# A change to a kernel

A Trainium2 kernel in Tile for eight cores. Each change is traced through the code before it is run; then its result is given, and at the end why.

## The inputs

From the reference program:

~~~python
kernel_name = 'mk_conv_preact_d2_conv_nchw384_ef7619'
~~~

The reference program's inputs, by name, type and shape, before any split over the cores:

~~~text
x: bfloat16 [8, 384, 32, 32]
L0_conv_ln_w: bfloat16 [384]
L0_conv_ln_b: bfloat16 [384]
L0_conv_in_proj_w: bfloat16 [1536, 384]
L0_conv_conv_w: bfloat16 [768, 3]
L0_conv_conv_b: bfloat16 [768]
L0_conv_x_proj_w: bfloat16 [56, 768]
L0_conv_dt_proj_w: bfloat16 [768, 24]
L0_conv_dt_proj_b: bfloat16 [768]
L0_conv_A_log: bfloat16 [768, 16]
L0_conv_D: bfloat16 [768]
L0_conv_out_proj_w: bfloat16 [384, 768]
L0_conv_mlp_w1: bfloat16 [1536, 384]
L0_conv_mlp_b1: bfloat16 [1536]
L0_conv_mlp_w2: bfloat16 [384, 1536]
L0_conv_mlp_b2: bfloat16 [384]
L1_conv_gate_w: bfloat16 [384, 4]
L1_conv_gate_b: bfloat16 [4]
L1_conv_w1: bfloat16 [4, 384, 384]
L1_conv_b1: bfloat16 [4, 384]
L1_conv_w2: bfloat16 [4, 384, 384]
L1_conv_b2: bfloat16 [4, 384]
~~~

## The kernel

This version passes the check below. Parts that the changes do not touch are left out, as marked.

~~~python
from contextlib import ExitStack
import ml_dtypes
import numpy as np
import concourse.bass as bass
from concourse import mybir
from concourse.libnrt import PhysicalAddress, get_dma_mask_from_physical, logical_to_physical_core_id
F32 = mybir.dt.float32
BF = mybir.dt.bfloat16
AF = mybir.ActivationFunctionType
ALU = mybir.AluOpType
AX = mybir.AxisListType
ET = mybir.EngineType
P = 128
CT = 3
DB = 6
NS = 16
HT = 12
L = 1024
TC = 512
NB = TC // P
SEGS = ((0, 0, 512), (1, 0, 256), (1, 256, 256))
def input_shard_spec():
    return {"x": (("core_a", "core_b", "hbm"), None, None, None)}
def kernel(tc, ins, outs):
    nc = tc.nc
    out = outs[0]
    with ExitStack() as es:
        es.enter_context(nc.allow_low_precision(reason="bf16 operands"))
        es.enter_context(nc.allow_non_contiguous_dma(reason="small parameter loads"))
        K = Kern(tc, ins, out, es)
        with tc.manual_schedule(engines={ET.PE, ET.Activation, ET.DVE, ET.Pool, ET.SP}):
            K.run()
class Kern:
    ZR = NB * NS * P
    def __init__(self, tc, ins, out, es):
        self.tc, self.nc, self.ins, self.out, self.es = tc, tc.nc, ins, out, es
        self.cp = es.enter_context(tc.tile_pool(name="cp", bufs=1))
        self.ps = es.enter_context(tc.tile_pool(name="ps", bufs=1, space=bass.MemoryType.PSUM))
        self.scanning, self.phase = False, None
        self.dram = es.enter_context(tc.tile_pool(name="dr", bufs=1, space=bass.MemoryType.DRAM))
    def c(self, shape, dt, name, tag=None, bufs=1):
        return self.cp.tile(shape, dt, name=name, tag=tag or name, bufs=bufs)
    def open_banks(self, scanning):
        if self.phase is not None:
            self.phase.close()
        self.phase = self.es.enter_context(ExitStack())
        self.scanning = scanning
        self.pb = self.phase.enter_context(
            self.tc.tile_pool(name="pb%d" % int(scanning) + ("a" if self.turn is None else "b"), bufs=1,
                              space=bass.MemoryType.PSUM)
        )
        self.turn = -1
    turn = None
    def g(self, dt=F32, tag="g"):
        n = 512 if dt == F32 else 1024
        if tag == "g":
            return self.ps.tile([P, n], dt, name="psg", tag="g", bufs=3)
        if tag == "y":
            return self.pb.tile([P, n], dt, name="psy", tag="y", bufs=1)
        if self.scanning:
            return self.pb.tile([P, 2 * n], dt, name="psb", tag="b", bufs=2)
        return self.pb.tile([P, n], dt, name="psb", tag="b", bufs=4)
    def nb(self):
        self.turn = (self.turn + 1) % 7
        return self.g(tag="gb"[self.turn % 2] if self.turn < 6 else "b")
    def act(self, out, in_, func, bias=0.0, scale=1.0):
        return self.nc.scalar.activation(out, in_, func, bias=bias, scale=scale)
    def warm(self, n):
        ps = self.nb()
        for _ in range(n):
            self.nc.tensor.matmul(
                ps[:].rearrange("p (a b) -> p a b", a=4), lhsT=self.ones[:],
                rhs=self.ones[:].unsqueeze(1).to_broadcast([P, 4, P]), start=True, stop=True,
            )
    def run(self):
        self.open_banks(False)
        self.load()
        self.params()
        sc, sh = self.groupnorm1()
        self.layernorm0(sc, sh)
        self.first_chunk(sc, sh)
        self.open_banks(True)
        self.scan_all()
        self.open_banks(False)
        self.tail()
    def load(self):
        nc, ins = self.nc, self.ins
        self.xt = self.c([P, CT, L], BF, "xt")
        xv = ins["x"][0].rearrange("(k p) h w -> p k (h w)", p=P)
        for k in range(CT):
            (nc.sync, nc.scalar, nc.sync)[k].dma_start(out=self.xt[:, k, :], in_=xv[:, k, :])
        nc.scalar.preload_act_table_set("natural_log_exp_and_others")
        grp = (np.arange(384)[:, None] // 12 == np.arange(384)[None, :] // 12)
        gt = nc.inline_tensor(np.ascontiguousarray(grp.astype(ml_dtypes.bfloat16)), name="grpmat")
        self.gmat = self.c([P, CT, 384], BF, "gmat")
        nc.scalar.dma_start(out=self.gmat[:], in_=gt[:, :].rearrange("(k p) c -> p k c", p=P))
        self.w_in = self.c([P, CT, HT * P], BF, "w_in", tag="w_in")
        wi = ins["L0_conv_in_proj_w"]
        nc.sync.dma_start_transpose(self.w_in[:, :, 0:DB * P], wi[0:DB * P, :])
        self.rows = self.c([64, P], BF, "rows")
        r = 0
        self.vec_at = {}
        for name, n in (
            ("L0_conv_ln_w", 3), ("L0_conv_ln_b", 3), ("L0_conv_conv_b", 6), ("L0_conv_dt_proj_b", 6),
            ("L0_conv_D", 6), ("L0_conv_mlp_b1", 12), ("L0_conv_mlp_b2", 3), ("L1_conv_b1", 12),
        ):
            src = ins[name]
            if len(src.shape) == 2:
                src = src.rearrange("e (k p) -> (e k) p", p=P)
            else:
                src = src.rearrange("(k p) -> k p", p=P)
            nc.sync.dma_start(out=self.rows[r:r + n, :], in_=src)
# ... lines 113 to 115 left out
        self.cw = self.c([P, DB, 3], BF, "cw")
        nc.gpsimd.dma_start(out=self.cw[:], in_=ins["L0_conv_conv_w"].rearrange("(j p) k -> p j k", p=P))
        self.nat_x = self.c([56, DB * P], BF, "nat_x", tag="hid", bufs=2)
        nc.gpsimd.dma_start(out=self.nat_x[:], in_=ins["L0_conv_x_proj_w"][:, :])
        self.nat_dt = self.c([P, DB, 24], BF, "nat_dt")
        nc.gpsimd.dma_start(out=self.nat_dt[:], in_=ins["L0_conv_dt_proj_w"].rearrange("(j p) r -> p j r", p=P))
        self.alog = self.c([P, DB, NS], BF, "alog")
        nc.gpsimd.dma_start(out=self.alog[:], in_=ins["L0_conv_A_log"].rearrange("(j p) n -> p j n", p=P))
        nc.sync.dma_start_transpose(self.w_in[:, :, DB * P:], wi[DB * P:, :])
    def late_loads(self):
        nc, ins = self.nc, self.ins
# ... lines 127 to 133 left out
        def small():
            nc.sync.dma_start(out=self.gw[:], in_=ins["L1_conv_gate_w"].rearrange("(k p) e -> p k e", p=P))
            nc.sync.dma_start(out=self.gb[:], in_=ins["L1_conv_gate_b"].rearrange("(a e) -> a e", a=1))
            nc.sync.dma_start(out=self.b2[:], in_=ins["L1_conv_b2"][:, :])
# ... lines 138 to 142 left out
    def zero_diag(self):
        nc = self.nc
        self.zd = self.dram.tile([P * (self.ZR + 1)], BF, name="zd")
        z = self.c([P, 2048], BF, "zeros", tag="hid", bufs=2)
        nc.gpsimd.memset(z[:], 0.0)
        full = self.zd[0:P * self.ZR].rearrange("(t b r) -> t b r", t=P, b=NB)
        nc.sync.dma_start(out=full, in_=z[:].unsqueeze(1).to_broadcast([P, NB, 2048]))
    def put_diag(self, half=0):
        diag = self.zd[:].rearrange("(t r) -> t r", r=self.ZR + 1)[:, 0:self.ZR]
        diag = diag.rearrange("t (m q) -> t m q", q=P)[:, half * 32:, 0]
        self.nc.sync.dma_start(out=diag, in_=self.bt[:, half:, :, :].rearrange("p h t n -> p (h t n)"))
    def get_diag(self, ch, half, parts=1):
        dg = self.c([P, NB, 8, P], BF, "dg", tag="dg", bufs=3)
        src = self.zd[0:P * self.ZR].rearrange("(t h b n q) -> t h b n q", t=P, h=2, b=NB, n=8)
        self.diag[ch, half] = dg
        m = NB // parts
        return [
            lambda i=i: self.nc.sync.dma_start(
                out=dg[:, i * m:(i + 1) * m, :, :], in_=src[:, half, i * m:(i + 1) * m, :, :]
            )
            for i in range(parts)
        ]
    def get_c(self, ch, half, parts=1):
        cb = self.c([P, 8, TC], BF, "cb", tag="cb", bufs=3)
        self.Cb[ch, half] = cb
        m = 8 // parts
        return [
            lambda i=i: self.nc.sync.dma_start(
                out=cb[:, i * m:(i + 1) * m, :],
                in_=self.cd[ch][half * 8 + i * m:half * 8 + (i + 1) * m, :].partition_broadcast(P),
            )
            for i in range(parts)
        ]
    def load_e1(self):
        self.w_e1 = self.c([P, CT, HT * P], BF, "w_e1", tag="w_in")
        self.nc.sync.dma_start_transpose(self.w_e1[:], self.ins["L1_conv_w1"].rearrange("e d c -> (e d) c"))
    def params(self):
        nc = self.nc
        self.ones = self.c([P, P], BF, "ones")
        nc.gpsimd.memset(self.ones[:], 1.0)
        self.ident = self.c([P, P], BF, "ident")
        nc.gpsimd.affine_select(
            self.ident[:], self.ones[:], pattern=[[1, P]], compare_op=ALU.is_equal, fill=0.0,
            base=0, channel_multiplier=-1,
        )
        self.inv_c = self.c([P, P], BF, "inv_c")
        nc.gpsimd.memset(self.inv_c[:], 1.0 / P)
        self.eps = self.c([P, 1], F32, "eps")
        nc.gpsimd.memset(self.eps[:], 1e-5)
        self.w_x = self.c([P, DB, 64], BF, "w_x")
        nc.gpsimd.memset(self.w_x[:], 0.0)
        self.xtail = self.c([P, DB, 2], BF, "xtail")
        nc.gpsimd.memset(self.xtail[:], 0.0)
        self.st2 = self.c([P, CT, 4, 6], F32, "st2")
        self.e0 = self.c([P, DB, 2, NS], F32, "e0")
# ... lines 198 to 201 left out
        for t in self.dA:
            nc.gpsimd.memset(t[:, :, 0:1], 0.0)
        self.zero_diag()
        self.warm(8)
        self.st1 = self.c([P, CT, 2, 6], F32, "st1")
        for k in range(CT):
            for h in range(2):
                nc.vector.bn_stats(self.st1[:, k, h, :], self.xt[:, k, h * 512:(h + 1) * 512])
    def params2(self):
        nc = self.nc
        pv = self.g(BF)
        nc.tensor.transpose(pv[:, 0:self.nrows], self.rows[0:self.nrows, :], self.ident[0:self.nrows, 0:self.nrows])
        self.vec = self.c([P, 64], F32, "vec")
        nc.vector.tensor_copy(self.vec[:, 0:self.nrows], pv[:, 0:self.nrows])
        def col(name):
            r = self.vec_at[name]
            return lambda k: self.vec[:, r + k:r + k + 1]
        self.v = {n: col(n) for n in self.vec_at}
    def params3(self):
# ... lines 221 to 232 left out
        self.A = self.c([P, DB, NS], F32, "A")
        self.act(self.A[:], self.alog[:], AF.Exp)
        nc.gpsimd.tensor_scalar(self.A[:], self.A[:], -1.0, None, op0=ALU.mult)
        self.dconv = self.c([P, DB, 3, P], BF, "dconv", tag="dconv")
        cwf = self.c([P, DB, 3], F32, "cwf")
        nc.gpsimd.tensor_copy(cwf[:], self.cw[:])
        nc.gpsimd.affine_select(
            self.dconv[:].rearrange("p j k q -> p (j k) q"),
            cwf[:].rearrange("p j k -> p (j k)").unsqueeze(2).to_broadcast([P, DB * 3, P]),
# ... lines 242 to 244 left out
        rD = self.vec_at["L0_conv_D"]
        nc.gpsimd.affine_select(
            self.dskip[:], self.vec[:, rD:rD + DB].unsqueeze(2).to_broadcast([P, DB, P]),
            pattern=[[0, DB], [1, P]], compare_op=ALU.is_equal, fill=0.0, base=0, channel_multiplier=-1,
        )
    def gn_affine(self, stats, nm):
# ... lines 251 to 261 left out
        for ko in range(CT):
            ks = [(k, i) for k in range(CT) if abs(k - ko) <= 1 for i in range(2)]
            for i, (k, part) in enumerate(ks):
                nc.tensor.matmul(
                    pg[:, ko * 2:ko * 2 + 2], lhsT=self.gmat[:, k, ko * P:(ko + 1) * P], rhs=mh[:, k, part, :],
                    start=(i == 0), stop=(i == len(ks) - 1),
                )
        gm = self.c([P, CT, 2], F32, nm + "gm")
        nc.vector.tensor_scalar(
            gm[:], pg[:, 0:CT * 2].rearrange("p (k s) -> p k s", s=2), 1.0 / 12.0, None, op0=ALU.mult
        )
        nc.vector.tensor_tensor(sq[:], gm[:, :, 0:1], gm[:, :, 0:1], op=ALU.mult)
# ... lines 274 to 276 left out
        sc = self.c([P, CT], F32, nm + "sc")
        self.act(sc[:], var[:], AF.Ln)
        self.act(sc[:], sc[:], AF.Exp, scale=-0.5)
        sh = self.c([P, CT], F32, nm + "sh")
        nc.vector.scalar_tensor_tensor(
# ... lines 282 to 284 left out
    def groupnorm1(self):
        r = self.gn_affine(self.st1, "g1")
        self.xn = self.c([P, CT, L], BF, "xn")
        return r
    def ln_norm(self, h, sc, sh):
        self.ln_scale(h, sc, sh)
        return self.ln_mean(h)
    def ln_scale(self, h, sc, sh):
        s = slice(h * 512, (h + 1) * 512)
        for k in range(CT):
            self.nc.vector.tensor_scalar(
                self.xn[:, k, s], self.xt[:, k, s], sc[:, k:k + 1], sh[:, k:k + 1], op0=ALU.mult, op1=ALU.add
            )
    def ln_mean(self, h):
        s = slice(h * 512, (h + 1) * 512)
        pm = self.g(tag="y")
        for k in range(CT):
            self.nc.tensor.matmul(pm[:], lhsT=self.inv_c[:], rhs=self.xn[:, k, s], start=(k == 0), stop=(k == 2))
        return pm
    def ln_center(self, h, k, pm, sq, pool):
# ... lines 305 to 308 left out
        )
        if pool is None:
            pass
        elif pool:
            self.nc.gpsimd.tensor_tensor(sq[k], d[:], d[:], op=ALU.mult)
        else:
            self.act(sq[k], d[:], AF.Square)
        return d
    def ln_var(self, sq, tag="y"):
        pe = self.g(tag=tag)
        for k in range(CT):
            self.nc.tensor.matmul(pe[:], lhsT=self.inv_c[:], rhs=sq[k], start=(k == 0), stop=(k == 2))
        return pe
    def ln_rstd(self, pe, v=None):
        if v is None:
            v = self.c([P, 512], F32, "lnv", tag="hid", bufs=2)[:]
        self.act(v, pe[:], AF.Ln, bias=self.eps[:], scale=1.0 / 3.0)
        rs = self.c([P, 512], BF, "lnr", tag="yg", bufs=6)
        self.act(rs[:], v, AF.Exp, scale=-0.5)
        return rs
    def ln_out(self, h, ds, rs, act=False):
        s = slice(h * 512, (h + 1) * 512)
        nc = self.nc
        for k in range(CT):
            nc.vector.tensor_tensor(ds[k][:], ds[k][:], rs[:], op=ALU.mult)
            w, b = self.v["L0_conv_ln_w"](k), self.v["L0_conv_ln_b"](k)
            if act:
                self.act(self.xn[:, k, s], ds[k][:], AF.Identity, bias=b, scale=w)
            else:
                nc.vector.tensor_scalar(self.xn[:, k, s], ds[k][:], w, b, op0=ALU.mult, op1=ALU.add)
    def layernorm0(self, sc, sh):
        sq = [self.h2[0][:, 0, :], self.h2[0][:, 1, :], self.h2[1][:, 0, :]]
        self.warm(8)
        pm = self.ln_norm(0, sc, sh)
        self.warm(6)
        ds = [self.ln_center(0, k, pm, sq, False) for k in range(CT)]
        pe = self.ln_var(sq)
        self.params2()
        self.params3()
        self.warm(9)
        rs = self.ln_rstd(pe, self.dA[4][:, 0, :])
        nc = self.nc
        nc.gpsimd.memset(self.dA[4][:, 0, 0:1], 0.0)
        self.ln_out(0, ds, rs)
    def first_chunk(self, sc, sh):
        nc = self.nc
        self.xc, self.dt, self.uT, self.diag, self.Cb, self.zs, self.cd, self.box, self.yg = ({} for _ in range(9))
        xms = []
        pss = [self.nb() for j in range(3)]
        for k in range(CT):
            for j in range(3):
# ... lines 360 to 363 left out
        for j in range(DB):
            if j < 3:
                ps = pss[j]
            else:
                ps = self.nb()
                self.mm3(ps, self.w_in, j * P, 0)
            xm = self.c([P, TC + 2], BF, "xm0", tag=("xm", "u")[j % 2], bufs=3)
            nc.gpsimd.tensor_copy(xm[:, 0:2], self.xtail[:, j, :])
            if j % 2:
                nc.vector.tensor_copy(xm[:, 2:TC + 2], ps[:])
            else:
                self.act(xm[:, 2:TC + 2], ps[:], AF.Copy)
            nc.gpsimd.tensor_copy(self.xtail[:, j, :], xm[:, TC:TC + 2])
            xms.append(xm)
        for j in range(DB):
            ps = self.nb()
            for k in range(3):
                nc.tensor.matmul(ps[:], lhsT=self.dconv[:, j, k, :], rhs=xms[j][:, k:k + TC], start=(k == 0), stop=(k == 2))
            xc = self.c([P, TC], BF, "xc", tag="xc", bufs=8)
            self.act(xc[:], ps[:], AF.Silu, bias=self.v["L0_conv_conv_b"](j))
            self.xc[0, j] = xc
        sq1 = self.c([P, CT, 512], BF, "xsq", tag="hid", bufs=2)
# ... lines 386 to 389 left out
        self.dbc_part(0, range(5, 6))
        ds1 = [self.ln_center(1, 0, pm1, sq1, None)]
        self.dbc_evac(0, nc.vector.tensor_copy)
        self.dt_part(0, 0)
        self.bt_part()
        self.dt_part(0, 1)
        self.bt_evac(nc.vector.tensor_copy, put=1)
        self.dt_evac(0, (0, 1))
        ds1 += [self.ln_center(1, k, pm1, sq1, None) for k in (1, 2)]
        cbs = self.get_c(0, 0, 2) + self.get_c(0, 1, 2)
        cbs[0]()
        dg = self.c([P, NB, 8, P], BF, "dg", tag="dg", bufs=3)
        self.diag[0, 0] = dg
        for i0 in (0, 4):
            for tb in range(NB):
                nc.gpsimd.affine_select(
                    dg[:, tb, i0:i0 + 4, :], self.bt[:, 0, tb, i0:i0 + 4].unsqueeze(2).to_broadcast([P, 4, P]),
                    pattern=[[0, 4], [1, P]], compare_op=ALU.is_equal, fill=0.0, base=0, channel_multiplier=-1,
                )
        self.u_unit(0, 0, nc.vector, pe=True)
        nc.scalar.preload_act_table_set("natural_log_exp_and_others")
        cbs[1]()
        self.get_diag(0, 1)[0]()
        self.late_c = cbs[2:]
        self.u_unit(0, 1, nc.vector)
        box = {}
        def squares():
            for k in range(CT):
                self.act(sq1[k], ds1[k][:], AF.Square)
        def var():
            box["pe"] = self.ln_var(sq1, "g")
        def rstd():
            box["rs"] = self.ln_rstd(box["pe"])
        self.ln1 = [squares, var, rstd, lambda: self.ln_out(1, ds1, box["rs"], act=True)]
    def dt_mm(self, ch, js):
        for j in js:
            self.dt_part(ch, j)
        self.dt_evac(ch, js)
    def dt_part(self, ch, j):
        ps = self.g()
        self.nc.tensor.matmul(ps[:], lhsT=self.w_dt[:, j * P:(j + 1) * P], rhs=self.dbc[0:24, :], start=True, stop=True)
        self.box["dt", j] = ps
    def dt_evac(self, ch, js):
        for j in js:
            dt = self.c([P, TC], BF, "dt", tag="dt", bufs=6)
            self.act(dt[:], self.box["dt", j][:], AF.Softplus, bias=self.v["L0_conv_dt_proj_b"](j))
            self.dt[ch, j] = dt
    def u_unit(self, ch, j, eng, pe=False):
        nc = self.nc
        u = self.c([P, TC + 2], BF, "u", tag="u", bufs=3)
        eng.tensor_tensor(u[:, 0:TC], self.dt[ch, j][:], self.xc[ch, j][:], op=ALU.mult)
        uT = self.c([P, NB, P], BF, "uT", tag="uT", bufs=6)
        if pe:
            pt = self.g(BF)
            for tb in range(NB):
                nc.tensor.transpose(pt[:, tb * P:(tb + 1) * P], u[:, tb * P:(tb + 1) * P], self.ident[:])
            nc.vector.tensor_copy(uT[:], pt[:, 0:NB * P].rearrange("p (t d) -> p t d", t=NB))
        else:
            nc.sync.dma_start_transpose(uT[:], u[:, 0:TC])
        self.uT[ch, j] = uT
    def dbc_unit(self, ch, evac):
        self.dbc_part(ch, range(DB))
        self.dbc_evac(ch, evac)
    def dbc_part(self, ch, js):
        if js[0] == 0:
            self.box["dbc"] = self.nb() if ch == 0 else self.g()
        for j in js:
            self.nc.tensor.matmul(
                self.box["dbc"][0:64, :], lhsT=self.w_x[:, j, :], rhs=self.xc[ch, j][:], start=(j == 0), stop=(j == DB - 1)
            )
    def dbc_evac(self, ch, evac):
        dbc = self.c([64, TC], BF, "dbc", tag="dbc", bufs=1)
        evac(dbc[:], self.box["dbc"][0:64, :])
        self.dbc = dbc
        cd = self.dram.tile([NS, TC], BF, name="cd%d" % ch)
        self.nc.sync.dma_start(out=cd[:, :], in_=dbc[48:64, :])
        self.cd[ch] = cd
    def bt_unit(self, ch, evac, put=0):
        self.bt_part()
        self.bt_evac(evac, put)
    def bt_part(self):
        pb = self.box["bt"] = self.g(BF)
        for tb in range(NB):
            self.nc.tensor.transpose(
                pb[:, tb * NS:(tb + 1) * NS], self.dbc[32:48, tb * P:(tb + 1) * P], self.ident[32:48, 32:48]
            )
    def bt_evac(self, evac, put=0):
        bt = self.c([P, 2, NB, 8], BF, "bt", tag="bt", bufs=1)
        evac(
            bt[:].rearrange("p h t n -> p t h n"),
            self.box["bt"][:, 0:NB * NS].rearrange("p (t h n) -> p t h n", t=NB, h=2),
        )
        self.bt = bt
        self.put_diag(put)
    def mm3(self, ps, w, col0, ch):
        for k in range(CT):
            self.nc.tensor.matmul(
                ps[:], lhsT=w[:, k, col0:col0 + P], rhs=self.xn[:, k, ch * TC:(ch + 1) * TC],
                start=(k == 0), stop=(k == CT - 1),
            )
    def z_part(self, ch, j):
        ps = self.box["z", j] = self.g()
        self.mm3(ps, self.w_in, (DB + j) * P, ch)
    def z_evac(self, ch, js):
        for j in js:
            zs = self.c([P, TC], BF, "zs", tag="zs", bufs=7)
            self.act(zs[:], self.box["z", j][:], AF.Silu)
            self.zs[ch, j] = zs
    def xm_part(self, ch, j):
        ps = self.box["xm", j] = self.g()
        self.mm3(ps, self.w_in, j * P, ch)
    def xm_evac(self, ch, js):
        for j in js:
            xm = self.c([P, TC + 2], BF, "xm", tag="xm", bufs=3)
            self.nc.gpsimd.tensor_copy(xm[:, 0:2], self.xtail[:, j, :])
            self.act(xm[:, 2:TC + 2], self.box["xm", j][:], AF.Copy)
            self.box["xms", j] = xm
    def conv_part(self, ch, j):
        ps = self.box["cv", j] = self.g()
        xm = self.box["xms", j]
        for k in range(3):
            self.nc.tensor.matmul(ps[:], lhsT=self.dconv[:, j, k, :], rhs=xm[:, k:k + TC], start=(k == 0), stop=(k == 2))
    def conv_evac(self, ch, js):
        for j in js:
            xc = self.c([P, TC], BF, "xc", tag="xc", bufs=8)
            self.act(xc[:], self.box["cv", j][:], AF.Silu, bias=self.v["L0_conv_conv_b"](j))
            self.xc[ch, j] = xc
    def plan(self):
        at, early = {}, {}
        nc = self.nc
        act_work = ("z_evac", "dt_evac", "xm_evac", "conv_evac", "dbc_evac", "bt_evac", "o_evac", "m1_evac",
                    "decay0_exp")
        def put(s, f, *a):
            if f.__name__ in act_work or f in (self.ln1[0], self.ln1[2], self.ln1[3]):
                early.setdefault(s // 2, []).append(lambda: f(*a))
            else:
                at.setdefault(s, []).append(lambda: f(*a))
        def group(s, part, evac, ch, js, lag=2, **kw):
            for i, j in enumerate(js):
                put(s + (i if lag else min(i, 1)), part, ch, j)
            put(s + len(js) - 1 + lag, evac, ch, js)
        A, B = (0, 1, 2), (3, 4, 5)
        copy = lambda o, i: self.act(o, i, AF.Copy)
        for s, u in zip((1, 4, 7, 10), self.ln1):
            put(s, u)
        put(1, self.late_c[0])
        put(3, self.late_c[1])
        for s, u in zip((12, 30, 40, 50, 66), self.late_loads()):
            put(s, u)
        group(12, self.z_part, self.z_evac, 0, A)
        for j in (2, 3, 4):
            put(17, self.dt_part, 0, j)
        put(20, self.dt_evac, 0, (2, 3, 4))
        put(20, self.dt_part, 0, 5)
        put(22, self.dt_evac, 0, (5,))
        for i, j in enumerate((2, 3, 4, 5)):
            put(22 + 3 * i, self.u_unit, 0, j, nc.gpsimd)
        group(30, self.xm_part, self.xm_evac, 1, A)
        group(35, self.z_part, self.z_evac, 0, B, 3)
        group(40, self.conv_part, self.conv_evac, 1, A, 0)
        group(46, self.xm_part, self.xm_evac, 1, B)
        group(51, self.z_part, self.z_evac, 1, A, 3)
        group(56, self.conv_part, self.conv_evac, 1, B, 0)
        put(62, self.dbc_part, 1, range(3)); put(63, self.dbc_part, 1, range(3, 6))
        put(65, self.dbc_evac, 1, copy)
        put(67, self.bt_part)
        put(68, self.bt_evac, copy)
        group(68, self.dt_part, self.dt_evac, 1, A)
        for i, j in enumerate(A):
            put(74 + 3 * i, self.u_unit, 1, j, nc.gpsimd)
            put(74 + 3 * i, self.decay0, j)
        def fetch(half, kind, i):
            if i == 0:
                self.box["f", kind] = (self.get_diag if kind == 0 else self.get_c)(1, half, 2)
            self.box["f", kind][i]()
        for s, half, kind, i in ((73, 0, 0, 0), (75, 0, 0, 1), (77, 0, 1, 0), (79, 0, 1, 1),
                                 (90, 1, 0, 0), (91, 1, 0, 1), (93, 1, 1, 0), (95, 1, 1, 1)):
            put(s, fetch, half, kind, i)
        put(82, self.decay0_exp, A)
        group(84, self.dt_part, self.dt_evac, 1, B)
        group(89, self.z_part, self.z_evac, 1, B, 3)
        for i, j in enumerate(B):
            put(90 + 3 * i, self.u_unit, 1, j, nc.gpsimd)
            put(90 + 3 * i, self.decay0, j)
        put(100, self.decay0_exp, B)
        for seg in (1, 2):
            for db in range(DB):
                put(96 + 48 * (seg - 1) + 8 * db - 7, self.inject, seg, db)
        put(99, self.load_e1)
        for k in range(CT):
            put(104 + 2 * k, self.o_part, 0, k, range(3))
            put(105 + 2 * k, self.o_part, 0, k, range(3, 6))
            put(107 + 2 * k, self.o_evac, 0, k)
        for i in range(2):
            group(112 + 12 * i, self.m1_part, self.m1_evac, 0, range(6 * i, 6 * i + 3))
            group(116 + 12 * i, self.m1_part, self.m1_evac, 0, range(6 * i + 3, 6 * i + 6), 0)
        for k in range(CT):
            for i in range(3):
                put(132 + 5 * k + i, self.m2_part, 0, k, range(4 * i, 4 * i + 4))
            put(136 + 5 * k, self.m2_fin, 0, k)
        for k in range(CT):
            put(152 + k, self.o_part, 1, k, range(6))
            put(154 + 2 * k, self.o_evac, 1, k)
        for h in range(6):
            put(161 + h // 2, self.m1_part, 1, h)
            put(164 + h // 3, self.m1_part, 1, h + 6)
        put(164, self.m1_evac, 1, range(6))
        put(166, self.m1_evac, 1, range(6, 12))
        for k in range(CT):
            for i in range(2):
                put(168 + 2 * k + i, self.m2_part, 1, k, range(6 * i, 6 * i + 6))
            put(171 + 2 * k, self.m2_fin, 1, k)
        for k in range(CT):
            put(177 + k, self.o_part, 2, k, range(3))
            put(185 + k, self.o_part, 2, k, range(3, 4))
        self.hold = {10, 20, 28, 58, 64, 82}
        return at, early
    def decay0(self, db):
        first = self.dt[1, db][:].rearrange("p (s t) -> p s t", s=2)[:, :, 0:1].to_broadcast([P, 2, NS])
        self.nc.gpsimd.tensor_tensor(
            self.e0[:, db, :, :], self.A[:, db, :].unsqueeze(1).to_broadcast([P, 2, NS]), first, op=ALU.mult
        )
    def decay0_exp(self, dbs):
        e = self.e0[:, dbs[0]:dbs[-1] + 1, :, :].rearrange("p d s n -> p (d s n)")
        self.act(e, e, AF.Exp)
    def inject(self, seg, db):
        v = self.c([P, NS], BF, "vinj", bufs=3)
        self.nc.gpsimd.tensor_tensor(v[:], self.e0[:, db, seg - 1, :], self.state[:, db, :], op=ALU.mult)
        self.vinj[seg, db] = v
    def scan_all(self):
        nc = self.nc
        groups = [(seg, db, n) for seg, (_, _, w) in enumerate(SEGS) for db in range(DB)
                  for n in range(0, NS, L // w)]
        LEAD, LAG = 4, 4
        yps, self.vinj = {}, {}
        pend = []
        at, early = self.plan()
        zeroed = {}
        def view(t, w):
            return t[:].rearrange("p a t -> p (a t)").rearrange("p (m t) -> p m t", t=w)
        def emit_exp(p):
            seg, db, n = groups[p]
            ch, off, w = SEGS[seg]
            dA = view(self.dA[p % 5], w)
            if zeroed.setdefault(p % 5, TC) != w:
                nc.vector.memset(dA[:, :, 0:1], 0.0)
                zeroed[p % 5] = w
            for i in range(L // w):
                self.act(
                    dA[:, i, 1:], self.dt[ch, db][:, off + 1:off + w], AF.Exp, scale=self.A[:, db, n + i:n + i + 1]
                )
        def side(s):
            for u in at.get(s, ()):
                u()
        def input_group(p):
            seg, db, n = groups[p]
            ch, off, w = SEGS[seg]
            pb = pbs[p] = self.g(tag="b")
# ... lines 648 to 653 left out
                        start=True, stop=(seg == 0 or tb > 0),
                    )
                if seg:
                    nc.tensor.matmul(
                        pb[:, i * w:i * w + 1], lhsT=self.ident[:], rhs=self.vinj[seg, db][:, n + i:n + i + 1],
                        start=False, stop=True,
                    )
        for p in range(LEAD):
            emit_exp(p)
        pbs, done = {}, LEAD
        input_group(0)
        for p, (seg, db, n) in enumerate(groups):
            ch, off, w = SEGS[seg]
            m = L // w
            for u in early.get(p, ()):
                u()
            while p not in self.hold and done < min(p + LEAD + 1, len(groups)):
                emit_exp(done)
                done += 1
            if p + 1 < len(groups):
                input_group(p + 1)
            pb = pbs.pop(p)
            h2 = self.h2[p % 4]
            nc.vector.tensor_tensor_scan(
                h2[:].rearrange("p a t -> p (a t)"), self.dA[p % 5][:].rearrange("p a t -> p (a t)"), pb[:],
                initial=0.0, op0=ALU.mult, op1=ALU.add,
            )
            hc = self.hc[p % 5]
            (nc.vector if p == len(groups) - 1 else nc.gpsimd).tensor_tensor(
                view(hc, w), view(h2, w), self.Cb[ch, n // 8][:, n % 8:n % 8 + m, off:off + w], op=ALU.mult
            )
            pend.append((seg, db, n, view(hc, w)))
            if seg < len(SEGS) - 1:
                nc.sync.dma_start(out=self.state[:, db, n:n + m], in_=view(h2, w)[:, :, w - 1])
            if p >= LAG:
                self.sum_group(pend.pop(0), yps)
            side(2 * p)
            side(2 * p + 1)
        for p in pend:
            self.sum_group(p, yps)
    def sum_group(self, item, yps):
        nc = self.nc
        seg, db, n, hc = item
        ch, off, w = SEGS[seg]
        m = L // w
        if n == 0:
            yp = yps[seg, db] = self.g(tag="y")
            nc.tensor.matmul(
                yp[:, 0:w], lhsT=self.dskip[:, db, :], rhs=self.xc[ch, db][:, off:off + w], start=True, stop=False
            )
        yp = yps[seg, db]
        for i in range(m):
            nc.tensor.matmul(yp[:, 0:w], lhsT=self.ident[:], rhs=hc[:, i, :], start=False, stop=(n + i == NS - 1))
        if n == NS - m:
            if off == 0:
                self.yg[ch, db] = self.c([P, TC], BF, "yg", tag="yg", bufs=6)
            nc.vector.tensor_tensor(
                self.yg[ch, db][:, off:off + w], yp[:, 0:w], self.zs[ch, db][:, off:off + w], op=ALU.mult
            )
    def o_part(self, seg, k, dbs):
        ch, off, w = SEGS[seg]
        if dbs[0] == 0:
            self.box["o", k] = self.g()
        for db in dbs:
            self.nc.tensor.matmul(
                self.box["o", k][:, 0:w], lhsT=self.w_out[:, db, k * P:(k + 1) * P],
                rhs=self.yg[ch, db][:, off:off + w], start=(db == 0), stop=(db == DB - 1),
            )
    def o_evac(self, seg, k, vector=False):
        w = SEGS[seg][2]
        if k == 0:
            self.t1 = self.c([P, CT, w], BF, "t1", tag="dconv")
        if vector:
            self.nc.vector.tensor_copy(self.t1[:, k, :], self.box["o", k][:, 0:w])
        else:
            self.act(self.t1[:, k, :], self.box["o", k][:, 0:w], AF.Copy)
    def m1_part(self, seg, h):
        w = SEGS[seg][2]
        per = TC // w
        if h % per == 0:
            self.box["bank"] = self.nb() if seg == 2 else self.g()
        ps = self.box["m1", h] = self.box["bank"][:, h % per * w:(h % per + 1) * w]
        for k in range(CT):
            self.nc.tensor.matmul(
                ps, lhsT=self.w_m1[:, k, h * P:(h + 1) * P], rhs=self.t1[:, k, :], start=(k == 0), stop=(k == CT - 1)
            )
    def m1_evac(self, seg, hs):
        w = SEGS[seg][2]
        for h in hs:
            if h % 6 == 0:
                self.box["hid", h // 6] = self.c([P, 6, w], BF, "hid", tag="hid", bufs=2)
            self.act(self.box["hid", h // 6][:, h % 6, :], self.box["m1", h], AF.Gelu, bias=self.v["L0_conv_mlp_b1"](h))
    def m2_part(self, seg, k, hs):
        w = SEGS[seg][2]
        if hs[0] == 0:
            self.box["m2", k] = self.nb() if seg == 2 else self.g()
        for h in hs:
            self.nc.tensor.matmul(
                self.box["m2", k][:, 0:w], lhsT=self.w_m2[:, h, k * P:(k + 1) * P],
                rhs=self.box["hid", h // 6][:, h % 6, :], start=(h == 0), stop=(h == HT - 1),
            )
    def m2_fin(self, seg, k):
        ch, off, w = SEGS[seg]
        t0 = ch * TC + off
        x2 = self.xt[:, k, t0:t0 + w]
        self.nc.vector.scalar_tensor_tensor(
            x2, self.box["m2", k][:, 0:w], self.v["L0_conv_mlp_b2"](k), x2, op0=ALU.add, op1=ALU.add
        )
        for i in range(0, w, 256):
            self.nc.vector.bn_stats(self.st2[:, k, (t0 + i) // 256, :], x2[:, i:i + 256])
    def mlp_last(self):
        for k in range(CT):
            self.o_part(2, k, range(DB - 2, DB))
        for k in range(CT):
            self.o_evac(2, k, k == 1)
        for h in range(HT):
            self.m1_part(2, h)
            self.m1_evac(2, (h,))
        self.nc.scalar.preload_act_table_set("natural_log_exp_and_others")
        self.m2_part(2, 0, range(9))
        self.m2_part(2, 1, range(9))
        for k in range(2):
            self.m2_part(2, k, range(9, HT))
            self.m2_fin(2, k)
        self.m2_part(2, 2, range(HT))
        self.m2_fin(2, 2)
    def tail(self):
        nc, tc = self.nc, self.tc
        self.mlp_last()
        self.warm(10)
        sc, sh = self.gn_affine(self.st2, "g2")
        self.warm(8)
        xn = self.xn
        for h in range(2):
            hs = slice(h * TC, (h + 1) * TC)
            for k in range(CT):
                if k == 2:
                    self.act(xn[:, k, hs], self.xt[:, k, hs], AF.Identity, bias=sh[:, k:k + 1], scale=sc[:, k:k + 1])
                else:
                    nc.vector.tensor_scalar(
                        xn[:, k, hs], self.xt[:, k, hs], sc[:, k:k + 1], sh[:, k:k + 1], op0=ALU.mult, op1=ALU.add
                    )
        NT = L // P
        pg = self.g(tag="y")
        for tb in range(NT):
            for k in range(CT):
                nc.tensor.matmul(
# ... lines 801 to 809 left out
        def layer1(h, es):
            for e in es:
                for d in range(CT):
                    ps = self.nb()
                    for k in range(CT):
                        nc.tensor.matmul(
                            ps[:], lhsT=self.w_e1[:, k, (e * CT + d) * P:(e * CT + d + 1) * P],
                            rhs=xn[:, k, h * TC:(h + 1) * TC], start=(k == 0), stop=(k == CT - 1),
                        )
                    self.act(hd(h, e, d), ps[:], AF.Relu, bias=self.v["L1_conv_b1"](e * CT + d))
        t3 = lambda nm: self.c([P, NT, 4], F32, nm)
        t2 = lambda nm: self.c([P, NT], F32, nm)
# ... lines 822 to 825 left out
        nc.vector.tensor_tensor(sco[:], pgv, bc(m), op=ALU.subtract)
        self.act(sco[:], sco[:], AF.Exp)
        layer1(0, range(1))
        sm = t2("gsum")
# ... lines 830 to 849 left out
        nc.vector.tensor_tensor(w1[:], v[1][:], v[0][:], op=ALU.subtract)
        self.act(w1[:], w1[:], AF.Exp)
        nc.vector.tensor_scalar(w1[:], w1[:], 1.0, None, op0=ALU.add)
        nc.vector.reciprocal(w1[:], w1[:])
        w1b = self.c([P, NT], BF, "w1b")
# ... lines 855 to 862 left out
        for h in range(2):
            pw = self.nb()
            for i in range(4):
                nc.tensor.matmul(
# ... lines 867 to 870 left out
        mine = self.c([1, 8], F32, "mine")
        nc.vector.tensor_scalar(mine[:], pa[0:1, 0:8], 1.0, None, op0=ALU.min)
        allf = self.c([1, 8, 8], F32, "allf")
        with tc.collective(replica_groups=[list(range(8))], shared_outs=[allf[:]], sems=1) as cc:
# ... lines 875 to 894 left out
        for h in range(2):
            pc = self.nb()
            for i in range(4):
                nc.tensor.matmul(
                    pc[0:4, i * P:(i + 1) * P], lhsT=cT[:, h * 4 + i, :], rhs=self.ident[:], start=True, stop=True
                )
            self.act(ce[:, h * 512:(h + 1) * 512], pc[0:4, :], AF.Copy)
        cbc = []
        for e in range(4):
# ... lines 904 to 906 left out
        def scale(h, es):
            for e in es:
                for d in range(CT):
                    nc.vector.tensor_tensor(hd(h, e, d), hd(h, e, d), cbc[e][:, h * TC:(h + 1) * TC], op=ALU.mult)
# ... lines 911 to 917 left out
        for h, k in pieces:
            s = slice(h * TC, (h + 1) * TC)
            ps = self.nb()
            nc.tensor.matmul(ps[:], lhsT=self.b2[:, k * P:(k + 1) * P], rhs=ce[:, s], start=True, stop=False)
            for e in range(4):
                for d in range(CT):
                    nc.tensor.matmul(
                        ps[:], lhsT=self.w_e2[:, d, (e * CT + k) * P:(e * CT + k + 1) * P], rhs=hd(h, e, d),
                        start=False, stop=(e == 3 and d == CT - 1),
                    )
            nc.vector.tensor_tensor(res[:, k, s], ps[:], self.xt[:, k, s], op=ALU.add)
# ... lines 929 to 931 left out
        with tc.collective(replica_groups=[list(range(8))], shared_outs=[e[:] for e in every], sems=6) as cc:
            for arm in tc.SwitchCoreId([ET.Pool, ET.SP]):
# ... lines 934 to 936 left out
                if rank:
                    root = PhysicalAddress.from_phys(phys[0], node_id=arm.node_id_4)
                    for i, (h, k) in enumerate(pieces):
                        cc.remote_dma(
                            every[i][:, rank, :], res[:, k, h * TC:(h + 1) * TC], remote_sem=cc.sems[i],
                            pid=root.pnc, routing_id=root.rid,
                            dma_engine_mask=get_dma_mask_from_physical(arm.pa.phys, phys[0]),
                        )
                else:
                    cc.wait_entry_barrier(synchronizes=[e[:] for e in every])
                    inc = sum(get_dma_mask_from_physical(q, phys[0]).bit_count() for q in phys[1:])
                    for i, (h, k) in enumerate(pieces):
                        s = slice(h * TC, (h + 1) * TC)
                        nc.sync.dma_start(out=outp(k)[:, 0, s], in_=res[:, k, s])
# ... lines 951 to 953 left out
~~~

## The check

Each version is built for the chip and then run in the instruction-level simulator with its race detector on. The run must end, and the outputs must be finite and agree with the reference within bounds. A version can fail by a data race, a semaphore race, a deadlock, NaN or inf, wrong values, a read of memory that it has not written, or a refusal by the build. The simulator fills memory that was never written with NaN and refuses most reads of bytes that still belong to an earlier tile. Tile gives a tile its slot at its first write; tiles of one tag take their slots in the order in which the code first writes them, while other ready work may be reordered; a deadlock over slots is found when the kernel is built.

## Change 1, to the kernel above

~~~diff
--- before.py
+++ after.py
@@ -65,8 +65,8 @@
         return self.g(tag="gb"[self.turn % 2] if self.turn < 6 else "b")
     def act(self, out, in_, func, bias=0.0, scale=1.0):
         return self.nc.scalar.activation(out, in_, func, bias=bias, scale=scale)
-    def warm(self, n):
-        ps = self.nb()
+    def warm(self, n, ps=None):
+        ps = self.nb() if ps is None else ps
         for _ in range(n):
             self.nc.tensor.matmul(
                 ps[:].rearrange("p (a b) -> p a b", a=4), lhsT=self.ones[:],
@@ -431,7 +431,7 @@
         self.box["dt", j] = ps
     def dt_evac(self, ch, js):
         for j in js:
-            dt = self.c([P, TC], BF, "dt", tag="dt", bufs=6)
+            dt = self.c([P, TC], BF, "dt", tag="dt", bufs=7)
             self.act(dt[:], self.box["dt", j][:], AF.Softplus, bias=self.v["L0_conv_dt_proj_b"](j))
             self.dt[ch, j] = dt
     def u_unit(self, ch, j, eng, pe=False):
@@ -492,8 +492,11 @@
         self.mm3(ps, self.w_in, (DB + j) * P, ch)
     def z_evac(self, ch, js):
         for j in js:
-            zs = self.c([P, TC], BF, "zs", tag="zs", bufs=7)
-            self.act(zs[:], self.box["z", j][:], AF.Silu)
+            if ch and j > 2:
+                zs = self.c([P, TC + 2], BF, "xm", tag="xm", bufs=3)
+            else:
+                zs = self.c([P, TC], BF, "zs", tag="zs", bufs=6)
+            self.act(zs[:, 0:TC], self.box["z", j][:], AF.Silu)
             self.zs[ch, j] = zs
     def xm_part(self, ch, j):
         ps = self.box["xm", j] = self.g()
@@ -552,12 +555,10 @@
         group(56, self.conv_part, self.conv_evac, 1, B, 0)
         put(62, self.dbc_part, 1, range(3)); put(63, self.dbc_part, 1, range(3, 6))
         put(65, self.dbc_evac, 1, copy)
-        put(67, self.bt_part)
+        put(66, self.bt_part)
         put(68, self.bt_evac, copy)
-        group(68, self.dt_part, self.dt_evac, 1, A)
-        for i, j in enumerate(A):
-            put(74 + 3 * i, self.u_unit, 1, j, nc.gpsimd)
-            put(74 + 3 * i, self.decay0, j)
+        group(67, self.dt_part, self.dt_evac, 1, A, 3)
+        group(72, self.dt_part, self.dt_evac, 1, B, 0)
         def fetch(half, kind, i):
             if i == 0:
                 self.box["f", kind] = (self.get_diag if kind == 0 else self.get_c)(1, half, 2)
@@ -565,44 +566,48 @@
         for s, half, kind, i in ((73, 0, 0, 0), (75, 0, 0, 1), (77, 0, 1, 0), (79, 0, 1, 1),
                                  (90, 1, 0, 0), (91, 1, 0, 1), (93, 1, 1, 0), (95, 1, 1, 1)):
             put(s, fetch, half, kind, i)
-        put(82, self.decay0_exp, A)
-        group(84, self.dt_part, self.dt_evac, 1, B)
-        group(89, self.z_part, self.z_evac, 1, B, 3)
+        for j, s in enumerate((74, 76, 79, 82, 85, 94)):
+            put(s, self.u_unit, 1, j, nc.gpsimd)
+            put(74 + j, self.decay0, j)
         for i, j in enumerate(B):
-            put(90 + 3 * i, self.u_unit, 1, j, nc.gpsimd)
-            put(90 + 3 * i, self.decay0, j)
-        put(100, self.decay0_exp, B)
+            put(78 + 2 * i, self.z_part, 1, j)
+        put(84, self.z_evac, 1, B)
+        put(88, self.decay0_exp, range(DB))
         for seg in (1, 2):
             for db in range(DB):
                 put(96 + 48 * (seg - 1) + 8 * db - 7, self.inject, seg, db)
         put(99, self.load_e1)
-        for k in range(CT):
-            put(104 + 2 * k, self.o_part, 0, k, range(3))
-            put(105 + 2 * k, self.o_part, 0, k, range(3, 6))
-            put(107 + 2 * k, self.o_evac, 0, k)
+        def spread(s, f, seg, *work):
+            for i, (k, js) in enumerate(work):
+                put(s + 2 * i, f, seg, k, js)
+        spread(104, self.o_part, 0, (0, range(4)), (0, range(4, 6)), (1, range(4)), (1, range(4, 6)),
+               (2, range(4)), (2, range(4, 6)))
+        for k in range(CT):
+            put(108 + 4 * k, self.o_evac, 0, k)
         for i in range(2):
-            group(112 + 12 * i, self.m1_part, self.m1_evac, 0, range(6 * i, 6 * i + 3))
-            group(116 + 12 * i, self.m1_part, self.m1_evac, 0, range(6 * i + 3, 6 * i + 6), 0)
-        for k in range(CT):
-            for i in range(3):
-                put(132 + 5 * k + i, self.m2_part, 0, k, range(4 * i, 4 * i + 4))
-            put(136 + 5 * k, self.m2_fin, 0, k)
-        for k in range(CT):
-            put(152 + k, self.o_part, 1, k, range(6))
-            put(154 + 2 * k, self.o_evac, 1, k)
+            for h in range(3):
+                put(117 + 12 * i + 2 * h, self.m1_part, 0, 6 * i + h)
+            put(122 + 12 * i, self.m1_evac, 0, range(6 * i, 6 * i + 3))
+            group(122 + 12 * i, self.m1_part, self.m1_evac, 0, range(6 * i + 3, 6 * i + 6), 0)
+        for k in range(CT):
+            spread(138 + 6 * k, self.m2_part, 0, *((k, range(4 * i, 4 * i + 4)) for i in range(3)))
+            put(145 + 6 * k, self.m2_fin, 0, k)
+        for k in range(CT):
+            put(156 + 2 * k, self.o_part, 1, k, range(6))
+            put(158 + 2 * k, self.o_evac, 1, k)
         for h in range(6):
-            put(161 + h // 2, self.m1_part, 1, h)
-            put(164 + h // 3, self.m1_part, 1, h + 6)
-        put(164, self.m1_evac, 1, range(6))
-        put(166, self.m1_evac, 1, range(6, 12))
-        for k in range(CT):
-            for i in range(2):
-                put(168 + 2 * k + i, self.m2_part, 1, k, range(6 * i, 6 * i + 6))
-            put(171 + 2 * k, self.m2_fin, 1, k)
-        for k in range(CT):
-            put(177 + k, self.o_part, 2, k, range(3))
-            put(185 + k, self.o_part, 2, k, range(3, 4))
-        self.hold = {10, 20, 28, 58, 64, 82}
+            put(163 + h // 2 * 2, self.m1_part, 1, h)
+            put(170 + h // 3, self.m1_part, 1, h + 6)
+        put(170, self.m1_evac, 1, range(6))
+        put(172, self.m1_evac, 1, range(6, 12))
+        for k in range(CT):
+            spread(175 + 4 * k, self.m2_part, 1, (k, range(6)), (k, range(6, 12)))
+            put(179 + 4 * k, self.m2_fin, 1, k)
+        for k in range(CT):
+            put(185 + 2 * k, self.o_part, 2, k, range(3))
+            put(190, self.o_part, 2, k, range(3, 4))
+            put(191, self.o_part, 2, k, range(4, 5))
+        self.hold = {10, 20, 28, 36, 61, 67, 85}
         return at, early
     def decay0(self, db):
         first = self.dt[1, db][:].rearrange("p (s t) -> p s t", s=2)[:, :, 0:1].to_broadcast([P, 2, NS])
@@ -685,10 +690,11 @@
             pend.append((seg, db, n, view(hc, w)))
             if seg < len(SEGS) - 1:
                 nc.sync.dma_start(out=self.state[:, db, n:n + m], in_=view(h2, w)[:, :, w - 1])
-            if p >= LAG:
+            while len(pend) > (LAG if p < len(groups) - 3 else 2):
                 self.sum_group(pend.pop(0), yps)
             side(2 * p)
             side(2 * p + 1)
+        self.warm(6, self.g(tag="b")[:, 0:TC])
         for p in pend:
             self.sum_group(p, yps)
     def sum_group(self, item, yps):
@@ -729,7 +735,7 @@
             self.act(self.t1[:, k, :], self.box["o", k][:, 0:w], AF.Copy)
     def m1_part(self, seg, h):
         w = SEGS[seg][2]
-        per = TC // w
+        per = TC // w if seg < 2 else 1
         if h % per == 0:
             self.box["bank"] = self.nb() if seg == 2 else self.g()
         ps = self.box["m1", h] = self.box["bank"][:, h % per * w:(h % per + 1) * w]
@@ -763,7 +769,7 @@
             self.nc.vector.bn_stats(self.st2[:, k, (t0 + i) // 256, :], x2[:, i:i + 256])
     def mlp_last(self):
         for k in range(CT):
-            self.o_part(2, k, range(DB - 2, DB))
+            self.o_part(2, k, range(DB - 1, DB))
         for k in range(CT):
             self.o_evac(2, k, k == 1)
         for h in range(HT):
~~~

### Trace

1. Hunks in order.
   - `warm` takes an optional `ps`.
   - The `dt` tag goes from 6 to 7 slots.
   - `z_evac` puts chunk 1, j 3..5 into tag `xm` (3 slots, [P, TC+2]); `zs` goes from 7 to 6.
   - In `plan`, `bt_part` moves to 66, both chunk 1 `dt` groups to 67 and 72, and the `u_unit`, `decay0`, `z_part`, `o_part`, `m1` and `m2` steps move. `decay0_exp` becomes one call at 88, and `hold` changes.
   - In `scan_all`, `pend` drains to 2 over the last three groups, and a `warm(6, ...)` on a `b` tile is added.
   - `m1_part` takes one bank per h in segment 2.
   - `mlp_last` keeps only db 5 of `o_part`.

2. Order frame. Groups: segment 0 has 6*8 = 48 (0..47), segment 1 has 6*4 = 24 (48..71), segment 2 has 72..95. In trip p the code writes `early[p]`, exps, `input_group(p+1)`, scan p, the multiply, `sum_group(p-4)`, `side(2p)`, `side(2p+1)`. Work named in `act_work`, and three of the four `ln1` units, at step s goes to `early[s//2]`; the rest goes to `side(s)`. The block is under `tc.manual_schedule` for all five engines, so written order is taken as queue order.

3. Does `dt` with 7 slots suffice? `dt[1,0]` takes the seventh slot; `dt[1,1..5]` take those of `dt[0,0..4]`. A is evacuated at 67+2+3 = 72, early[36]; B at 72+2 = 74, early[37]. `dt[0,4]` feeds exps 32..39. Trip 35 runs `done` to 40, so exp 39 is written before early[37]. The hold at 36 delays only exp 40. `while p not in self.hold and done < min(p + LEAD + 1, len(groups))` closes it.

4. PSUM `g` (3 slots) around there: dbc is written at trip 31 and evacuated in early[32]; bt at side 66, evacuated in early[34]. A parts are at 67 (trip 33), 68 and 69 (trip 34, after the bt copy). B parts at 72, 73, 73 follow early[36]. z parts at 78, 80, 82 follow early[37] and are evacuated in early[42]. Never more than three are live.

5. Can `zs` with 6 slots stall? `zs[1,2]` (early[28]) needs `zs[0,2]`, last read when `sum_group(23)` runs in trip 27. It is earlier in the code, and exps for scan 27 are already issued, so there is no cycle. `zs[1,3..5]` in tag `xm` need the chunk 1 B `xm` tiles, last read by `conv_part` at 56 and 57 (trip 28), well before early[42]. The write is `zs[:, 0:TC]` and reads stay below TC. SBUF: one 1 KiB `dt` slot more, one `zs` slot less.

6. `u_unit` slots: `uT[1,4]` at 85 (trip 42) needs `uT[0,4]`, last used by `input_group(39)` in trip 38. `uT[1,5]` at 94 (trip 47) needs `input_group(47)`, written in trip 46. Both come earlier. `decay0` at 74..79 follows early[37]; the single `decay0_exp` in early[44] follows all six, and the first `inject` at 89 is side work of trip 44. Each e0 value is exponentiated once.

7. `o_part` of segment 0, six items at 104 + 2i:
   - k=0 at 104 and 106 (trips 52, 53);
   - k=1 at 108 and 110 (54, 55);
   - k=2 at 112 and 114 (56, 57).
   
   Evacuations at 108, 112, 116 run in early[54], [56], [58], after their parts. The newest input, `yg[0,5]`, is written by `sum_group(47)` in trip 51, so the values are ready.

8. Does the later k=2 hold a `yg` slot too long? `self.yg[ch, db] = self.c([P, TC], BF, "yg", tag="yg", bufs=6)` gives six slots. `yg[0,0..5]` fill all six after trip 51. The next `yg` tile is `yg[1,0]`, made when `n == NS - m` with `off == 0`: in segment 1 m = 4, so n = 12, group 51, whose `sum_group` runs in trip 55. Its DVE multiply is the first write and needs `yg[0,0]` released. Readers of `yg[0,0]` are `o_part` k = 0 at 104, k = 1 at 108 and k = 2 at 112. The last is in `side(112)`, trip 56, after the write. Before the change, k=2 with `range(3)` stood at 108 (trip 54), ahead of it.

9. A later reader alone need not hang if PE can reach it. PE queue from trip 55: `sum_group(51)` matmuls, side 110, then `input_group(57)`, `sum_group(52)`, side 112. `input_group(57)` takes a `b` slot freed by scan 55, which precedes the blocked multiply on DVE, so it goes through. `sum_group(52)` has n = 0 for (segment 1, db 1) and executes `yp = yps[seg, db] = self.g(tag="y")`. Tag `y` has `bufs=1`. Its one bank holds `yps[1,0]`, whose last reader is exactly the DVE multiply of group 51.

10. The cycle: the DVE multiply into `yg[1,0]` waits for PE's `o_part(0, 2, range(4))`. That stands in the PE queue behind the `dskip` matmul of `sum_group(52)`, which waits for the `y` bank. That bank is freed only by the same DVE multiply. Could other `yg` slots be free? The `lnr` tiles of that tag only occupy slots; six live chunk 0 tiles fill the tag whatever came before. Only hoisting the o_part over sum_group work on PE would break the cycle, and the manual schedule speaks against that.

11. Remaining places:
    - m1 parts at 117, 119, 121 are evacuated in early[61], 122 and 123 in early[62]; i = 1 repeats 12 steps later.
    - m2 ends at 154 with its last fin at 157; segment 1 `o_part` at 156, 158, 160 has evacuations in early[79], [80], [81].
    - m1 at 163..167 evacuates in early[85], 170 and 171 in early[86].
    - Segment 2 `o_part` for db 4 at 191 is in trip 95; the shortened `pend` pops group 91 in trip 93, so `yg[1,4]` is complete.
    - `mlp_last` adds db 5 with the stop flag.
    - The extra `warm` writes 512 fp32 columns, one bank, of a fresh `b` tile that nobody reads.
    
    None of these fails. Lines of `input_group` are left out, but its slot use is printed.

12. Weighing: the slot counts of `dt`, `zs`, `xm`, `uT` and `g` close. The `yg` slot does not: its release moved from trip 54 to trip 56, while its next write stays in trip 55 and the one `y` bank ties PE to DVE. The forecast is a deadlock over slots, found at build.

Verdict before the run: it deadlocks (chance of passing: 7 in 100).

### Result

The version deadlocked.

~~~text
concourse.bass_interp.DeadlockException: Deadlock detected!
Tile yg_1797 (needed by I-1798, InstTensorTensor from kernel.py::716) is waiting for a slot of tag 'yg' (without tag= or offset=, a tile's tag is its name) of pool 'cp' (bufs=6); all of that tag's slots are held by yg_1109, yg_1291, yg_1491, yg_1681, yg_736, yg_918.
Tile psy_1822 (needed by I-1823, InstMatmult from kernel.py::707) is waiting for a slot of tag 'y' of pool 'pb1b' (bufs=1); all of that tag's slots are held by psy_1703.
If the tiles on a line above must be live at the same time, raise bufs= for their tag or give some of them another tag.
Core 0, ins I-1819, InstTensorScalarPtr from kernel.py::682 deadlocked waiting for instruction I-1798, InstTensorTensor from kernel.py::716 to start in instruction I-1819
Core 0, ins I-1820, InstTensorTensor from kernel.py::687 deadlocked waiting for instruction I-1819, InstTensorScalarPtr from kernel.py::682 to complete in instruction I-1820
Core 0, ins I-1821, InstDMACopy from kernel.py::692 deadlocked waiting for instruction I-1819, InstTensorScalarPtr from kernel.py::682 to complete in instruction I-1821
Core 0, ins I-1824, InstMatmult from kernel.py::712 deadlocked waiting for instruction I-1823, InstMatmult from kernel.py::707 to start in instruction I-1824
Core 0, ins I-1825, InstMatmult from kernel.py::712 deadlocked waiting for instruction I-1824, InstMatmult from kernel.py::712 to start in instruction I-1825
Core 0, ins I-1826, InstMatmult from kernel.py::712 deadlocked waiting for instruction I-1825, InstMatmult from kernel.py::712 to start in instruction I-1826
Core 0, ins I-1829, InstMatmult from kernel.py::724 deadlocked waiting for instruction I-1827, InstMatmult from kernel.py::712 to start in instruction I-1829
Core 0, ins I-1830, InstMatmult from kernel.py::724 deadlocked waiting for instruction I-1829, InstMatmult from kernel.py::724 to start in instruction I-1830
[cut]
~~~

## Trying a fix

Steps 8 to 10 found it: yg_1797 needs the slot of yg[0,0] while all six are held, and psy_1822 waits for psy_1703's single bank. The repair must put `o_part(0, 2, range(4))` ahead of sum_group(52) on PE; step 109 also precedes trip 55's `yg` write.

~~~diff
--- before.py
+++ after.py
@@ -581,6 +581,7 @@
             for i, (k, js) in enumerate(work):
                 put(s + 2 * i, f, seg, k, js)
-        spread(104, self.o_part, 0, (0, range(4)), (0, range(4, 6)), (1, range(4)), (1, range(4, 6)),
-               (2, range(4)), (2, range(4, 6)))
+        spread(104, self.o_part, 0, (0, range(4)), (0, range(4, 6)), (1, range(4)), (1, range(4, 6)))
+        put(109, self.o_part, 0, 2, range(4))
+        put(114, self.o_part, 0, 2, range(4, 6))
         for k in range(CT):
             put(108 + 4 * k, self.o_evac, 0, k)
~~~

The last reader of yg[0,0] now stands in trip 54, before the `yg[1,0]` write of trip 55, so the ring opens. The three `g` slots hold k = 0, 1 and 2 at most, and k = 0 is evacuated in early[54]. Reads of db 4 and 5 stay at 114, long before `yg[1,4]` is made. The remaining risk is a second fault in the later moves of `m1` and `m2` steps, whose slots count out as sufficient. Chance of passing: 88 in 100.

The patched version passed the check.

The run confirms that moving the first `o_part` of k = 2 to 109 removes the deadlock, and the check found no second fault; the patched version was not run on a chip. The patch cures the fault and gives up only the even spacing of those parts. "The repair must put" is too strong: `bufs=7` on `yg` would also break the ring, though the SBUF total is not printed and no run tested it.

## Why change 1 failed

The rule comes from the message and the code: a slot can be reused only after the old tile's readers, and under the manual schedule each queue keeps its written order. In the starting kernel the k = 2 parts stood at 108 and 109, both in trip 54, so every reader of `yg[0,0]` was written at least one trip before the next first write of the tag.

On a chip. The build stops while the instructions are being ordered, so no program exists and nothing reaches a chip.

The trace in hindsight. Steps 8 to 10 decided it and hold: the full `yg` tag, the last reader in trip 56, and the `y` bank that ties PE to DVE. Step 10 left open whether PE might hoist the `o_part`; the deadlock settles that it did not. Step 7 showed the values ready, and step 8 rightly kept slot release apart from that. The slot counts of `dt`, `zs`, `xm` and `uT` are unchanged in the patched version, which passed.

To carry over. When a plan moves readers of a fully occupied tag later, find the trip of that tag's next first write and check, for at least one old tile of the tag, that every reader is written earlier, or that neither it nor anything ahead of it in its queue waits for that write, be it through a slot, a value or another queue. Here the wait ran through a one-slot PSUM tag.
